# A change to a kernel

A Trainium2 kernel in raw Bass. Each change is traced through the code before it is run; then its result is given, and at the end why.

## The inputs

From the reference program:

~~~python
kernel_name = 'mk_gnn_resnorm_d4_gnn_r32_0b03c5'
~~~

The reference program's inputs, by name, type and shape:

~~~text
x: float32 [3125, 16]
src: int32 [100000]
dst: int32 [100000]
edge_attr_16: float32 [100000, 16]
edge_attr_2: float32 [100000, 2]
edge_attr_3: float32 [100000, 3]
edge_attr_48: float32 [100000, 48]
L1_gnn_fc0_w1: float32 [48, 48]
L1_gnn_fc0_b1: float32 [48]
L1_gnn_fc0_w2: float32 [48, 320]
L1_gnn_fc0_b2: float32 [320]
L1_gnn_fc1_w1: float32 [48, 48]
L1_gnn_fc1_b1: float32 [48]
L1_gnn_fc1_w2: float32 [48, 320]
L1_gnn_fc1_b2: float32 [320]
L1_gnn_bn0_gs: float32 [16]
L1_gnn_bn0_bs: float32 [16]
L1_gnn_bn0_gv: float32 [4]
L1_gnn_bn1_gs: float32 [16]
L1_gnn_bn1_bs: float32 [16]
L2_gnn_W_enet: float32 [2, 256]
L2_gnn_b_enet: float32 [256]
L2_gnn_W_root: float32 [16, 16]
L2_gnn_bias: float32 [16]
L2_gnn_gamma: float32 [16]
L2_gnn_beta: float32 [16]
L3_gnn_W1: float32 [16, 16]
L3_gnn_b1: float32 [16]
L3_gnn_W2: float32 [16, 16]
L3_gnn_b2: float32 [16]
~~~

## The kernel

This version passes the check below. Parts that the changes do not touch are left out, as marked.

~~~python
from contextlib import ExitStack
import concourse.bass as bass
from concourse import mybir
ALU = mybir.AluOpType
ACT = mybir.ActivationFunctionType
AX = mybir.AxisListType
F32 = mybir.dt.float32
BF16 = mybir.dt.bfloat16
F16 = mybir.dt.float16
I32 = mybir.dt.int32
F32R = mybir.dt.float32r
RMAX = bass.bass_isa.ReduceOp.max
P = 128
N = 3125
E = 100000
D = 16
NB = -(-N // P)
NP_ = NB * P
T = 8
SUP = T * P
NSUP = 98
EP = NSUP * SUP
PAIRS = NSUP // 2
EK = 48
NV = 4
MJ = D + NV
MF = D + 3 * NV
EPS = 1e-5
DUMP = NP_ - 1
NC = 5
NH = NB // NC
CW = NC * P
MP = [2 * (MF + 1), 2 * D]
QUADS = PAIRS // 2
GW = NH * 3 * D
AW = NH * D
ABANK = 512 // AW
BIAS = NB - 1
assert PAIRS % 2 == 1 and NSUP % 2 == 0 and EP >= E and NP_ > N
def repeat(ap, axis, n):
    wide = ap.unsqueeze(axis)
    shape = list(wide.shape)
    shape[axis] = n
    return wide.broadcast_to(shape)
def build(nc, a):
    with ExitStack() as ctx:
        def sb(name, shape, dt=F32):
            return ctx.enter_context(nc.sbuf_tensor(name, shape, dt))
        def sem(name):
            return ctx.enter_context(nc.semaphore(name))
        with nc.sbuf_tensor("big", [P, 2, T, NH * MP[0]], F32R) as big, nc.sbuf_tensor("oh5", [P, 2, T, CW], F32R) as oh5:
            pass
        oht = sb("oht", [P, 2, NC, SUP], BF16)
        mk = sb("mk", [P, 2, T, GW], BF16)
        sb("rest", [P, 2 * T * (NH * MP[0] + CW) - NC * SUP - T * GW])
        dst_i = sb("dst_i", [P, NSUP, T], I32)
        dst_f = sb("dst_f", [P, NSUP, T])
        src_i = sb("src_i", [P, NSUP, T], I32)
        src_f = sb("src_f", [P, NSUP, T])
        src_h = sb("src_h", [P, NSUP, T])
        src_v = sb("src_v", [P, NSUP, T])
        src_n = sb("src_n", [P, NSUP, T])
        rhat = sb("rhat", [P, NSUP, T, 3])
        rn = sb("rn", [P, NSUP, T])
# ... lines 65 to 68 left out
        rsq = xtf[:, 0:NSUP * T * 3]
        iota_f = sb("iota_f", [P, NP_])
        pid_i = sb("pid_i", [P, 1], I32)
        pid_f = sb("pid_f", [P, 1])
        ident = sb("ident", [P, P])
        ones = sb("ones", [P, P])
        zeros = sb("zeros", [P, 512], BF16)
        mask = sb("mask", [P, NB])
# ... lines 77 to 91 left out
        oh_h = sb("oh_h", [P, 2, T, NH])
        eat = sb("eat", [P, 2, SUP])
        ht = sb("ht", [P, 2, SUP])
        idx = sb("idx", [P, 2, T], I32)
        gb = sb("gb", [P, 2, T, 32])
        vb = eat[:, :, 0:SUP // 2].bitcast(F16)
        pid_c = sb("pid_c", [P, NC])
        vprod = sb("vprod", [P, T, NV, 3])
# ... lines 100 to 104 left out
        tabb = sb("tabb", [P, NB, 3, D], BF16)
        w1 = [sb(f"w1_{l}", [P, P]) for l in range(2)]
        b1 = [sb(f"b1_{l}", [EK, 1]) for l in range(2)]
        w2 = [sb(f"w2_{l}", [P, MJ * D]) for l in range(2)]
        par = sb("par", [P, 9, D])
# ... lines 110 to 118 left out
        row_v = accf[:, SUP:SUP + SUP // 2].bitcast(F16)
        row_f = ht[0:NSUP, 0, :]
        row_h = ht[0:NSUP, 1, :]
        t1 = sb("t1", [P, NB, 32])
        t2 = sb("t2", [P, NB, 32])
# ... lines 124 to 138 left out
        ps = ctx.enter_context(nc.psum_tensor("ps", [P, 8, 512], F32))
        psf = ps[:, :, :].rearrange("p b n -> p (b n)")
        TBANK = [0, 1, 2, 3, 4, 6, 7]
# ... lines 142 to 153 left out
        s_str = sem("s_str")
        s_sts = sem("s_sts")
# ... lines 156 to 184 left out
        mk_used = {p: sem(f"mk_used{p}") for p in (3, 4)}
        eat_in = [[sem(f"eat_in{l}_{b}") for b in range(2)] for l in range(2)]
        h_mm = [sem(f"h_mm{l}") for l in range(2)]
        h_act = [sem(f"h_act{l}") for l in range(2)]
        w_mm = [sem(f"w_mm{l}") for l in range(2)]
        p_done = [sem(f"p_done{l}") for l in range(2)]
        r_done = [sem(f"r_done{l}") for l in range(2)]
        q_done = [sem(f"q_done{l}") for l in range(2)]
        m_hi = [sem(f"m_hi{l}") for l in range(2)]
        m_lo = [sem(f"m_lo{l}") for l in range(2)]
        l_done = [sem(f"l_done{l}") for l in range(2)]
        a_abs = [sem(f"a_abs{l}") for l in range(2)]
        a_done = [sem(f"a_done{l}") for l in range(2)]
        o_done = [sem(f"o_done{l}") for l in range(2)]
        sc_mm = [sem(f"sc_mm{l}") for l in range(2)]
        vp_done = sem("vp_done")
        vh_done = sem("vh_done")
        vl_done = sem("vl_done")
        tabs = [nc.dram_tensor(f"table{p}", (NP_, w), F32, kind="Internal").ap()
                for p, w in enumerate([D, MF, D, 3 * D // 2, 3 * D // 2])]
        tabw = [D, MF, D, 3 * D // 2, 3 * D // 2]
        vtab = nc.dram_tensor("vtab", (NSUP, SUP), F16, kind="Internal").ap()
# ... lines 207 to 216 left out
        WIN = {0: 0, 2: 1, 3: 2, 4: 3}
        def load_window(eng, s):
            word = eng.value_load(win[0:1, bass.ds(s, 1)], min_val=0, max_val=(1 << 23) - 1)
            lo = eng.snap(word & 31, min_val=0, max_val=NB - 1)
            hi = eng.snap((word >> 5) & 31, min_val=1, max_val=NB)
            off = eng.snap(word >> 10, min_val=0, max_val=4096)
            return lo, hi, off
        @block.sync
        def _(sp):
# ... lines 226 to 232 left out
            for l in range(2):
                sp.dma_start(w1[l][0:EK, :], a[f"w1_{l}"]).then_inc(s_par, 16)
                sp.dma_start(b1[l][:, :], a[f"b1_{l}"].rearrange("(k o) -> k o", o=1)).then_inc(s_par, 16)
                sp.dma_start(w2[l][0:EK + 1, :], a[f"w2_{l}"]).then_inc(s_par, 16)
            sp.dma_start(wst[0:2 * D, :], a["w_enet"]).then_inc(s_par, 16)
            sp.dma_start(wst[2 * D:3 * D, :], a["b_enet"]).then_inc(s_par, 16)
            sp.dma_start(wst[3 * D:4 * D, :], a["w_root"]).then_inc(s_par, 16)
            sp.dma_start(gw1[:, :], a["gw1"]).then_inc(s_par, 16)
            sp.dma_start(gw2[:, :], a["gw2"]).then_inc(s_par, 16)
            for i, n in enumerate(["gs0", "bs0", "gv0", "gs1", "bs1", "bias", "gamma", "beta", "gb1"]):
                k = a[n].shape[0]
                sp.dma_start(par[:, i, 0:k], a[n].rearrange("(o k) -> o k", o=1).broadcast_to([P, k])).then_inc(s_par, 16)
            sp.dma_start(c2[:, :], a["gb2"].rearrange("(o k) -> o k", o=1).broadcast_to([P, D])).then_inc(s_par, 16)
            sp.wait_ge(s_rowv, 1)
            sp.dma_start(vtab, row_v).then_inc(s_vtab, 16)
            with sp.Fori(0, PAIRS) as i:
                for b in range(2):
                    sp.wait_ge(ea_lo, i * 2 + b + 1)
                    sp.dma_start(ea16[:, b, :, :].rearrange("p t f -> p (t f)"),
                                 e16[bass.ds(i * 2 + b, 1), :, :].rearrange("o p f -> p (o f)")).then_inc(ea_in[b], 16)
            def store_table(p):
                sp.wait_ge(s_tabr, p + 1)
                rows = tab[:, :, 0:tabw[p]] if p < 3 else tabbf
                sp.dma_start(tabs[p].rearrange("(q p) f -> p q f", p=P), rows).then_inc(s_tab, 16)
            def load_idx(p, b, s):
                sp.dma_start(idx[:, b, :], gidxv[p][bass.ds(s, 1), :, :].rearrange("o p t -> p (o t)")).then_inc(idx_in[p][b], 16)
            def load_eat(l, b, s):
                sp.wait_ge(h_mm[l], s * 2 + 1)
                sp.dma_start(eat[0:EK, b, :], a["eat"][bass.ds(s, 1), :, :].rearrange("o k n -> k (o n)")).then_inc(eat_in[l][b], 16)
            for p in range(3):
                store_table(p)
                for b in range(2):
                    if p < 2:
                        load_eat(p, b, b)
                    load_idx(p, b, b)
                with sp.Fori(1, PAIRS) as i:
                    for b in range(2):
                        if p < 2:
                            load_eat(p, b, i * 2 + b)
                        sp.wait_ge(g_in[p][b], i * 16 * T)
                        load_idx(p, b, i * 2 + b)
            def load_vb(p, k, s):
                sp.dma_start(vb[:, k, :], vtab[bass.ds(s, 1), :].broadcast_to([P, SUP])).then_inc(vb_in[p][k], 16)
            def refill(p, i, k):
                sp.wait_ge(g_in[p][k], i * 16 * T)
                load_idx(p, k, i * 4 + 2 * k)
                sp.wait_ge(oht_done[p], (i * 2 + k - 1) * NC)
                load_vb(p, k, i * 4 + 2 * k + 1)
            for p in (3, 4):
                store_table(p)
                for k in range(2):
                    load_vb(p, k, 2 * k + 1)
                    load_idx(p, k, 2 * k)
                with sp.Fori(1, QUADS) as i:
                    for k in range(2):
                        refill(p, i, k)
                refill(p, QUADS, 0)
            sp.wait_ge(s_fin, 1)
            full = N // P
            sp.dma_start(a["out"][0:full * P, :].rearrange("(q p) f -> p q f", p=P), x[:, 0:full, :]).then_inc(s_out, 16)
            sp.dma_start(a["out"][full * P:N, :], x[0:N - full * P, full, :]).then_inc(s_out, 16)
            sp.wait_ge(s_out, 32)
            sp.wait_ge(s_tab, 16 * 5)
        @block.gpsimd
        def _(pool):
            nc.gpsimd.iota(iota_i[:, :], [[1, NP_]], base=0, channel_multiplier=0).then_inc(s_iota, 1)
# ... lines 299 to 308 left out
            def gather(p, b, seen):
                pool.sem_inc(s_zero, 1)
                pool.wait_ge(idx_in[p][b], seen * 16)
                pool.sem_inc(s_zero, 1)
                for t in range(T):
                    nc.gpsimd.indirect_dma_start(
                        out=gb[:, b, t, 0:tabw[p]], out_offset=None, in_=tabs[p],
                        in_offset=bass.IndirectOffsetOnAxis(ap=idx[:, b, t:t + 1], axis=0)).then_inc(g_in[p][b], 16)
            for p in range(3):
                pool.wait_ge(s_tab, 16 * (p + 1))
                with pool.Fori(0, PAIRS) as i:
                    for b in range(2):
                        s = i * 2 + b
                        if p < 2:
                            pool.wait_ge(p_done[p], s * T + 1)
                        else:
                            pool.wait_ge(vp_done, s * 3 + 1)
                        gather(p, b, i + 1)
            for p in (3, 4):
                def gather_pair(i, k):
                    pool.wait_ge(g_used[p], i * 2 + k + 1)
                    gather(p, k, i + 1)
# ... lines 331 to 333 left out
                        gather_pair(i, k)
                gather_pair(QUADS, 0)
        @block.scalar
        def _(act):
            taken = [0]
            def root(out, in_):
                act.wait_ge(s_sqi, taken[0] + 1)
                nc.scalar.activation(out, in_, ACT.Sqrt).then_inc(s_sqo, 1)
                taken[0] += 1
            def node_root():
                root(r1_root[:, :], r1[:, :])
            def stat_root():
                root(sv_root[:, :], sv[:, 0:D])
            root(rn_root, rn[:, :, :].rearrange("p s t -> p (s t)"))
            with act.Fori(0, PAIRS) as i:
                for b in range(2):
                    act.wait_ge(ea_in[b], (i + 1) * 16)
                    act.wait_ge(row_used[0], i * 2 + b + 1)
                    nc.scalar.activation(vals[:, b, :, 0:D], ea16[:, b, :, :], ACT.Copy).then_inc(ea_cp, 1)
            act.wait_ge(s_par, 16 * 21)
            node_root()
            node_root()
            for l in range(2):
                act.sem_inc(a_done[l], 2)
                with act.Fori(0, PAIRS) as i:
                    for b in range(2):
                        s = i * 2 + b
                        def hidden(c):
                            act.wait_ge(h_mm[l], s * 2 + c + 4)
                            if c == 0:
                                act.wait_ge(w_mm[l], s * T + 1)
                            nc.scalar.activation(ht[0:EK, b, c * 512:(c + 1) * 512], ps[0:EK, 5, :], ACT.Relu,
                                                 bias=b1[l][:, 0:1]).then_inc(h_act[l], 1)
                        def source_onehots(g):
                            act.wait_ge(sc_mm[l], s * T + 7 + 4 * g)
                            for t in range(g * 4, g * 4 + 4):
                                nc.scalar.activation(oh5[:, b, t, :], iota_f[:, 0:CW], ACT.Abs,
                                                     bias=src_n[:, bass.ds(s, 1), t]).then_inc(a_abs[l], 1)
                            act.wait_ge(a_abs[l], s * T + g * 4 + 4)
                            nc.scalar.activation(oh5[:, b, g * 4:g * 4 + 4, :], oh5[:, b, g * 4:g * 4 + 4, :].bitcast(F32),
                                                 ACT.Relu, bias=ones[:, 0:1], scale=-1.0).then_inc(a_done[l], 1)
                        hidden(0)
                        source_onehots(0)
                        hidden(1)
                        source_onehots(1)
                stat_root()
                if l == 0:
                    stat_root()
                else:
                    node_root()
            with act.Fori(0, PAIRS) as i:
                for b in range(2):
                    s = i * 2 + b
                    act.wait_ge(vp_done, s * 3 + 7)
                    act.wait_ge(row_used[1], s + 1)
                    nc.scalar.activation(v96[:, b, :, 0, :], v48[:, b, :, :], ACT.Copy).then_inc(vh_done, 1)
            stat_root()
            node_root()
            for k in range(2):
                act.wait_ge(s_thi, k + 1)
                nc.scalar.activation(hh[:, :, :], t1[:, :, 0:D], ACT.Tanh).then_inc(s_th, 1)
            node_root()
        @block.tensor
        def _(pe):
            def zero_bank(bk):
                return nc.tensor.matmul(ps[:, bk, :], zeros[:, 0:P], zeros[:, :], start=True, stop=False, skip_group_check=True)
            def window_matmuls(w, s, rhs_of, out_of):
                lo, hi, off = load_window(pe, s)
                with pe.Fori(lo, hi) as c:
                    c = nc.s_assert_within(c, 0, NB - 1, skip_runtime_bounds_check_because="a block index out of the window table")
                    for h in range(2):
                        pe.wait_ge(oh_ready[w][h], off + c + 1)
                        for u in range(T // 2):
                            mm = nc.tensor.matmul(out_of(c), (oh_r if w < 2 else oh_b)[:, h, u, :], rhs_of(h * (T // 2) + u),
                                                  start=False, stop=False, skip_group_check=True)
                        mm.then_inc(oh_used[w][h], 1)
            def partition_sum(k):
                pe.wait_ge(s_str, k + 1)
                nc.tensor.matmul(ps[:, 5, 0:32], ones[:, :], stat[:, :], start=True, stop=True,
                                 skip_group_check=True).then_inc(s_sts, 1)
            def node_product(k, rows, wts):
                K = wts.shape[0]
                pe.wait_ge(s_nmi, k + 1)
                for q in range(NB):
                    tr = nc.tensor.transpose(ps[0:K, TBANK[q // 4], (q % 4) * P:(q % 4 + 1) * P], rows(q), ident[:, :])
                tr.then_inc(s_nmt, 1)
                pe.wait_ge(s_nmc, (k + 1) * 7)
                for q in range(NB):
                    mm = nc.tensor.matmul(ps[:, 5, 64 + q * D:64 + (q + 1) * D], xt[0:K, q, :], wts,
                                          start=True, stop=True, skip_group_check=True)
                mm.then_inc(s_nmo, 1)
            pe.wait_ge(s_setup, 1)
# ... lines 426 to 433 left out
            with pe.Fori(0, PAIRS) as i:
                for b in range(2):
                    s = i * 2 + b
                    pe.wait_ge(ea_cp, s + 1)
                    pe.wait_ge(ea_lo, s + 3)
                    window_matmuls(0, s, lambda t: vals[:, b, t, :], lambda c: psf[:, bass.ds(c * 64, 2 * (D + 1))])
                    nc.tensor.matmul(ps[:, 6, 0:32], zeros[:, 0:P], zeros[:, 0:32], start=True, stop=True)\
                        .then_inc(row_used[0], 1)
            nc.tensor.matmul(ps[:, 6, 0:32], zeros[:, 0:P], zeros[:, 0:32], start=True, stop=True).then_inc(s_accd, 1)
            for l in range(2):
                W = NH * MP[l]
                pe.wait_ge(s_node, l + 1)
                pe.sem_inc(h_mm[l], 3)
                pe.sem_inc(w_mm[l], 9)
                pe.sem_inc(sc_mm[l], 9)
                for bk in range(5):
                    zero_bank(bk)
                def scatter_tile(s, b, t):
                    if t < 2:
                        b, t = b, t + T - 2
                        pe.wait_ge(o_done[l], s * 4 + 1)
                    else:
                        b, t = 1 - b, t - 2
                        if t % 2 == 0:
                            pe.wait_ge(o_done[l], s * 4 + t // 2 + 2)
                        if t % 4 == 0:
                            pe.wait_ge(a_done[l], s * 2 + t // 4 + 1)
                    for c in range(NC):
                        out = ps[:, c, 0:W] if l == 0 else ps[:, c // 3, (c % 3) * W:(c % 3 + 1) * W]
                        mm = nc.tensor.matmul(out, oh5[:, b, t, c * P:(c + 1) * P], big[:, b, t, 0:W],
                                              start=False, stop=False, skip_group_check=True)
                    mm.then_inc(sc_mm[l], 1)
                with pe.Fori(0, PAIRS) as i:
                    for b in range(2):
                        s = i * 2 + b
                        def hidden(c):
                            pe.wait_ge(h_act[l], s * 2 + c + 1)
                            nc.tensor.matmul(ps[:, 5, :], w1[l][:, :], eat[:, b, c * 512:(c + 1) * 512],
                                             start=True, stop=True).then_inc(h_mm[l], 1)
                        pe.wait_ge(eat_in[l][b], (i + 1) * 16)
                        hidden(0)
                        for t in range(T):
                            if t == 2:
                                hidden(1)
                            if t % 4 == 0:
                                pe.wait_ge(h_act[l], s * 2 + t // 4 + 2)
                            pe.wait_ge(p_done[l], s * T + t + 8)
                            nc.tensor.matmul(ps[:, 6 + t % 2, 0:MJ * D], ht[:, b, t * P:(t + 1) * P],
                                             w2[l][:, :], start=True, stop=True).then_inc(w_mm[l], 1)
                            scatter_tile(s, b, t)
                for t in range(T):
                    scatter_tile(NSUP, 0, t)
                for t in range(2):
                    scatter_tile(NSUP + 1, 1, t)
                nc.tensor.matmul(ps[:, 7, 0:32], zeros[:, 0:P], zeros[:, 0:32], start=True, stop=True).then_inc(s_accd, 1)
                if l == 0:
                    for k in range(3):
                        partition_sum(k)
                else:
                    for k in range(3, 5):
                        partition_sum(k)
            pe.wait_ge(s_node, 3)
            for bk in range(7):
                zero_bank(bk)
            with pe.Fori(0, PAIRS) as i:
                for b in range(2):
                    s = i * 2 + b
                    pe.wait_ge(vl_done, s + 3)
                    window_matmuls(1, s, lambda t: v96[:, b, t, :, :].rearrange("p k f -> p (k f)"),
                                   lambda c: psf[:, bass.ds(c * 128, 6 * D)])
                    nc.tensor.matmul(ps[:, 7, 0:32], zeros[:, 0:P], zeros[:, 0:32], start=True, stop=True)\
                        .then_inc(row_used[1], 1)
            nc.tensor.matmul(ps[:, 7, 0:32], zeros[:, 0:P], zeros[:, 0:32], start=True, stop=True).then_inc(s_accd, 1)
            node_product(0, lambda q: acc[:, q, :], wst[:, :])
            for k in range(5, 7):
                partition_sum(k)
            node_product(1, lambda q: x[:, q, :], gw1[:, :])
            for p in (3, 4):
                w = p - 1
# ... lines 513 to 517 left out
                def sums_of(c):
                    at = pe.snap(c * AW + ((c * 43) >> 8) * (512 - ABANK * AW), min_val=0, max_val=5 * 512 - AW)
                    return at
                def gather_tiles(j, k, g):
# ... lines 522 to 526 left out
                    for u in range(2):
                        e = (2 * g + u) * P
                        for c in range(NC):
                            mm = nc.tensor.matmul(ps[:, 5 + g % 3, u * GW:(u + 1) * GW], oht[:, k, c, e:e + P],
                                                  tabc[:, c, :, :], start=(c == 0), stop=(c == NC - 1),
                                                  skip_group_check=True)
                    mm.then_inc(gm_done[p], 1)
                def idle_matmul():
                    return nc.tensor.matmul(ps[:, 4, 480:512], zeros[:, 0:P], zeros[:, 0:32], start=False, stop=False,
                                            skip_group_check=True)
                def step(j, i, k, ahead):
                    s = i * 4 + 2 * k
                    pe.wait_ge(g_in[p][k], (i + 1) * 16 * T)
                    conv_windows(w, s, lambda t: [gb[:, k, t, 0:3 * D // 2].bitcast(BF16)], 3 * D)
                    idle_matmul().then_inc(g_used[p], 1)
                    gather_tiles(j, k, 3)
                    pe.wait_ge(mk_done[p], j * 4 + 9)
                    conv_windows(w, s + 1, lambda t: [mk[:, k, t, n * AW:(n + 1) * AW] for n in range(3)], AW)
                    idle_matmul().then_inc(mk_used[p], 1)
                    if ahead:
                        for g in range(3):
                            gather_tiles(j + 1, 1 - k, g)
                def conv_windows(w, s, parts_of, width):
                    lo, hi, off = load_window(pe, s)
                    with pe.Fori(lo, hi) as c:
                        c = nc.s_assert_within(c, 0, NB - 1, skip_runtime_bounds_check_because="a block index out of the window table")
                        at = sums_of(c)
                        for h in range(2):
                            pe.wait_ge(oh_ready[w][h], off + c + 1)
                            for u in range(T // 2):
                                for part in parts_of(h * (T // 2) + u):
                                    mm = nc.tensor.matmul(psf[:, bass.ds(at, width)], oh_b[:, h, u, :], part,
                                                          start=False, stop=False, skip_group_check=True)
                            mm.then_inc(oh_used[w][h], 1)
                for g in range(3):
                    gather_tiles(0, 0, g)
                with pe.Fori(0, QUADS) as i:
                    for k in range(2):
                        step(i * 2 + k, i, k, True)
                step(PAIRS - 1, QUADS, 0, False)
                idle_matmul().then_inc(s_accd, 1)
# ... lines 568 to 570 left out
        def _(dve):
            V = nc.vector
            chain = [0]
            def link(ins):
                chain[0] += 1
                ins.then_inc(s_dve, 1)
                dve.wait_ge(s_dve, chain[0])
            def bc(ap, n):
                return repeat(ap, len(ap.shape), n)
            roots = [2]
            def square_root(v, root, tmp, k):
                dve.wait_ge(s_sqo, k)
                link(V.tensor_scalar(tmp, root, 1e-30, None, ALU.max))
                link(V.reciprocal(tmp, tmp))
                link(V.tensor_tensor(tmp, tmp, v, ALU.mult))
                link(V.tensor_tensor(root, root, tmp, ALU.add))
                link(V.tensor_scalar(root, root, 0.5, None, ALU.mult))
# ... lines 588 to 658 left out
            def window_onehots(w, s):
                lo, hi, off = load_window(dve, s)
                with dve.Fori(lo, hi) as c:
                    c = nc.s_assert_within(c, 0, NB - 1, skip_runtime_bounds_check_because="a block index out of the window table")
                    for h in range(2):
                        dve.wait_ge(oh_used[w][h], off + c + 1)
                        d = dst_f[:, bass.ds(s, 1), h * 4:h * 4 + 4].rearrange("p o t -> p (o t)")
                        cols = repeat(iota_f[:, bass.ds(c * P, P)], 1, T // 2)
                        V.tensor_tensor((oh_r if w < 2 else oh_b)[:, h, :, :], bc(d, P), cols, ALU.is_equal).then_inc(oh_ready[w][h], 1)
            def one_sup(ap3, s):
                return ap3[:, bass.ds(s, 1), :].rearrange("p o t -> p (o t)")
            with dve.Fori(0, PAIRS) as i:
                for b in range(2):
                    s = i * 2 + b
                    window_onehots(0, s)
            def layer_norm(xx):
                link(V.tensor_reduce(r1[:, :], xx, AX.X, ALU.add))
                link(V.tensor_scalar(r1[:, :], r1[:, :], 1.0 / D, None, ALU.mult))
                link(V.tensor_tensor(xx, xx, bc(r1[:, :], D), ALU.subtract))
                link(V.tensor_tensor(t2[:, :, 0:D], xx, xx, ALU.mult))
                link(V.tensor_reduce(r1[:, :], t2[:, :, 0:D], AX.X, ALU.add))
                roots[0] += 1
                V.tensor_scalar(r1[:, :], r1[:, :], 1.0 / D, EPS, ALU.mult, ALU.add).then_inc(s_sqi, 1)
                square_root(r1[:, :], r1_root[:, :], r1_t[:, :], roots[0])
                link(V.reciprocal(r1[:, :], r1_root[:, :]))
                link(V.tensor_tensor(xx, xx, bc(r1[:, :], D), ALU.mult))
            def clear_scatter():
                link(V.memset(big[:, 0, T - 2:T, :].bitcast(F32), 0.0))
                link(V.memset(oh5[:, 0, T - 2:T, :].bitcast(F32), 0.0))
                link(V.memset(oh5[:, 1, :, :].bitcast(F32), 0.0))
                link(V.memset(oh_h[:, 1, :, :], 0.0))
                link(V.memset(msg[:, 1, :, :], 0.0))
            stats = [0]
            def node_sum(src, n):
                V.tensor_reduce(stat[:, 0:n], src.rearrange("p q f -> p f q"), AX.X, ALU.add).then_inc(s_str, 1)
                stats[0] += 1
                dve.wait_ge(s_sts, stats[0])
            def over_nodes(ap, f):
                return repeat(ap, 1, NB)
            def batch_norm(xx, g, b_):
                node_sum(xx, D)
                link(V.tensor_scalar(sm[:, 0:D], ps[:, 5, 0:D], 1.0 / N, None, ALU.mult))
                link(V.tensor_tensor(xx, xx, over_nodes(sm[:, 0:D], D), ALU.subtract))
                link(V.tensor_tensor(xx, xx, bc(mask[:, :], D), ALU.mult))
                link(V.tensor_tensor(t2[:, :, 0:D], xx, xx, ALU.mult))
                node_sum(t2[:, :, 0:D], D)
                roots[0] += 1
                V.tensor_scalar(sv[:, 0:D], ps[:, 5, 0:D], 1.0 / N, EPS, ALU.mult, ALU.add).then_inc(s_sqi, 1)
                square_root(sv[:, 0:D], sv_root[:, :], sv_t[:, :], roots[0])
                link(V.reciprocal(sv[:, 0:D], sv_root[:, :]))
# ... lines 709 to 714 left out
            a0 = psf[:, 0:NB * 64].rearrange("p (q f) -> p q f", f=64)
            V.tensor_scalar(r1[:, :], a0[:, :, D], 1.0, None, ALU.add).then_inc(s_sqi, 1)
            square_root(r1[:, :], r1_root[:, :], r1_t[:, :], 2)
            link(V.reciprocal(dinv[:, :], r1_root[:, :]))
            link(V.tensor_scalar(rcd[:, :], a0[:, :, D], 1.0, None, ALU.max))
            link(V.reciprocal(rcd[:, :], rcd[:, :]))
            link(V.tensor_copy(t1[:, :, 0:D], a0[:, :, 0:D]))
            link(V.tensor_tensor(t1[:, :, 0:D], t1[:, :, 0:D], a0[:, :, D + 1:2 * D + 1], ALU.add))
            link(V.tensor_tensor(t1[:, :, 0:D], t1[:, :, 0:D], bc(rcd[:, :], D), ALU.mult))
            link(V.tensor_tensor(x[:, :, :], x[:, :, :], t1[:, :, 0:D], ALU.add))
            layer_norm(x[:, :, :])
            V.tensor_copy(tab[:, :, 0:D], x[:, :, :]).then_inc(s_tabr, 1)
            clear_scatter()
            dve.sem_inc(s_node, 1)
            for l in range(2):
                p = l
                dve.sem_inc(h_act[l], 1)
                dve.sem_inc(p_done[l], 9)
                dve.sem_inc(r_done[l], 2)
                dve.sem_inc(o_done[l], 1)
                dve.sem_inc(m_lo[l], 1)
                dve.sem_inc(l_done[l], 1)
                if l == 0:
                    dve.sem_inc(q_done[l], 1)
                W = MF if l == 0 else D
                L = W + 1 if l == 0 else W
                I_, J_ = (D, MJ) if l == 0 else (MJ, D)
                m0 = NV if l == 0 else 0
                def split_messages(s, b):
                    dve.wait_ge(r_done[l], s * 4 + 2)
                    if l == 0:
                        dve.wait_ge(q_done[l], s + 1)
                    dve.wait_ge(o_done[l], s * 4 + 1)
                    V.tensor_copy(parts[l][:, b, :, 0:W], msg[:, b, :, m0:m0 + W]).then_inc(m_hi[l], 1)
                def low_messages(s, b):
                    dve.wait_ge(m_hi[l], s + 1)
                    V.tensor_tensor(parts[l][:, b, :, L:L + W], msg[:, b, :, m0:m0 + W],
                                    parts[l][:, b, :, 0:W].bitcast(F32), ALU.subtract).then_inc(m_lo[l], 1)
                def spread_messages(s, b, g):
                    if g == 0:
                        dve.wait_ge(l_done[l], s + 1)
                        dve.wait_ge(m_lo[l], s + 2)
                        dve.wait_ge(sc_mm[l], s * T + 1)
                    if g == 3:
                        dve.wait_ge(sc_mm[l], s * T + 3)
                    V.tensor_tensor(big[:, b, 2 * g:2 * g + 2, 0:NH * MP[l]].rearrange("p t (h f) -> p t h f", h=NH),
                                    repeat(parts[l][:, b, 2 * g:2 * g + 2, :].bitcast(F32), 2, NH),
                                    bc(oh_h[:, b, 2 * g:2 * g + 2, :], MP[l]), ALU.mult).then_inc(o_done[l], 1)
                with dve.Fori(0, PAIRS) as i:
                    for b in range(2):
                        s = i * 2 + b
                        rh = rhat[:, bass.ds(s, 1), :, :].rearrange("p o t c -> p (o t) c")
                        dve.wait_ge(g_in[p][b], (i + 1) * 16 * T)
                        if l == 1:
                            V.tensor_tensor(vprod[:, :, :, :], gb[:, b, :, 0:12].rearrange("p t (j c) -> p t j c", c=3),
                                            repeat(rh, 2, NV), ALU.mult).then_inc(q_done[l], 1)
                            dve.wait_ge(q_done[l], s * 2 + 1)
                            V.tensor_reduce(gb[:, b, :, 28:32], vprod[:, :, :, :], AX.X, ALU.add).then_inc(q_done[l], 1)
                            dve.wait_ge(q_done[l], s * 2 + 2)
                        def reduce_pair(g):
                            pv = prod[:, (2 * g) % 4:(2 * g) % 4 + 2, :].rearrange("p t (i j) -> p t i j", j=J_)
                            dve.wait_ge(p_done[l], s * T + 2 * g + 11)
                            if g == 0:
                                dve.wait_ge(m_lo[l], s + 1)
                            V.tensor_reduce(msg[:, b, 2 * g:2 * g + 2, 0:J_], pv.rearrange("p t i j -> p t j i"),
                                            AX.X, ALU.add).then_inc(r_done[l], 1)
                        for t in range(T):
                            dve.wait_ge(w_mm[l], s * T + t + 10)
                            if t % 2 == 0:
                                dve.wait_ge(r_done[l], s * 4 + t // 2 + 1)
                            xin = gb[:, b, t, 0:D] if l == 0 else gb[:, b, t, 12:32]
                            wv = ps[:, 6 + t % 2, 0:MJ * D].rearrange("p (i j) -> p i j", j=J_)
                            pv = prod[:, t % 4, :].rearrange("p (i j) -> p i j", j=J_)
                            V.tensor_tensor(pv, wv, bc(xin, J_), ALU.mult).then_inc(p_done[l], 1)
                            if t % 2 == 0 and t > 0:
                                reduce_pair(t // 2 - 1)
                            if t == 0:
                                split_messages(s, 1 - b)
                            if t == 1:
                                low_messages(s, 1 - b)
                            if t % 2 == 1:
                                spread_messages(s, 1 - b, t // 2)
                        dve.wait_ge(o_done[l], s * 4 + 5)
                        V.tensor_tensor(oh_h[:, b, :, :], bc(one_sup(src_h, s), NH), repeat(iota_f[:, 0:NH], 1, T),
                                        ALU.is_equal).then_inc(l_done[l], 1)
                        reduce_pair(3)
                        if l == 0:
                            dve.wait_ge(r_done[l], s * 4 + 6)
                            V.tensor_tensor(msg[:, b, :, MJ:MJ + 12].rearrange("p t (j c) -> p t j c", c=3),
                                            bc(msg[:, b, :, 0:NV], 3), repeat(rh, 2, NV),
                                            ALU.mult).then_inc(q_done[l], 1)
                split_messages(NSUP, 1)
                low_messages(NSUP, 1)
                for g in range(4):
                    spread_messages(NSUP, 1, g)
                dve.wait_ge(s_accd, l + 2)
                if l == 0:
                    t1c = t1[:, :, :].rearrange("p (h c) f -> p h c f", c=NC)
                    rcc = rcs[:, :].rearrange("p (h c) -> p h c", c=NC)
                    for c in range(NC):
                        av = ps[:, c, 0:NH * MP[0]].rearrange("p (h f) -> p h f", h=NH)
                        link(V.tensor_scalar(rcc[:, :, c], av[:, :, MF], 1.0, None, ALU.max))
                        link(V.tensor_copy(t1c[:, :, c, 0:MF], av[:, :, 0:MF]))
                        link(V.tensor_tensor(t1c[:, :, c, 0:MF], t1c[:, :, c, 0:MF], av[:, :, MF + 1:2 * MF + 1], ALU.add))
                    link(V.reciprocal(rcs[:, :], rcs[:, :]))
                    link(V.tensor_tensor(rcs[:, :], rcs[:, :], mask[:, :], ALU.mult))
                    link(V.tensor_tensor(t1[:, :, 0:MF], t1[:, :, 0:MF], bc(rcs[:, :], MF), ALU.mult))
                    link(V.tensor_scalar(tab[:, :, 12:MF], t1[:, :, 0:D], 0.25, None, ALU.mult))
                    link(V.tensor_scalar(tab[:, :, 0:12], t1[:, :, D:MF], 0.25 * 3.0 ** 0.5, None, ALU.mult))
                    batch_norm(tab[:, :, 12:MF], GS0, BS0)
                    link(V.tensor_tensor(t2[:, :, 0:12], tab[:, :, 0:12], tab[:, :, 0:12], ALU.mult))
                    node_sum(t2[:, :, 0:12], 12)
                    link(V.tensor_copy(sm[:, 0:12], ps[:, 5, 0:12]))
                    link(V.tensor_reduce(sv[:, 0:NV], sm[:, 0:12].rearrange("p (j c) -> p j c", c=3), AX.X, ALU.add))
                    roots[0] += 1
# ... lines 830 to 836 left out
                    dve.sem_inc(s_node, 1)
                else:
                    t1c = t1[:, :, :].rearrange("p (h c) f -> p h c f", c=NC)
                    for c in range(NC):
                        W5 = NH * MP[1]
                        av = ps[:, c // 3, (c % 3) * W5:(c % 3 + 1) * W5].rearrange("p (h f) -> p h f", h=NH)
                        link(V.tensor_copy(t1c[:, :, c, 0:D], av[:, :, 0:D]))
                        link(V.tensor_tensor(t1c[:, :, c, 0:D], t1c[:, :, c, 0:D], av[:, :, D:2 * D], ALU.add))
                    link(V.tensor_tensor(t1[:, :, 0:D], t1[:, :, 0:D], bc(rcs[:, :], D), ALU.mult))
                    link(V.tensor_scalar(t1[:, :, 0:D], t1[:, :, 0:D], float(MJ) ** -0.5, None, ALU.mult))
                    batch_norm(t1[:, :, 0:D], GS1, BS1)
                    link(V.tensor_tensor(x[:, :, :], x[:, :, :], t1[:, :, 0:D], ALU.add))
                    layer_norm(x[:, :, :])
                    dve.wait_ge(s_tab, 32)
# ... lines 851 to 853 left out
            def node_product(K):
                k = products[0]
                products[0] += 1
                dve.wait_ge(s_nmt, k + 1)
                for j in range(7):
                    n = min(4, NB - 4 * j)
                    V.tensor_copy(xt[0:K, 4 * j:4 * j + n, :],
                                  ps[0:K, TBANK[j], 0:n * P].rearrange("k (n c) -> k n c", c=P)).then_inc(s_nmc, 1)
                dve.wait_ge(s_nmo, k + 1)
                return ps[:, 5, 64:64 + NB * D].rearrange("p (q f) -> p q f", f=D)
            def scaled_table(res):
                link(V.tensor_tensor(tab[:, :, 0:D], res, bc(dinv[:, :], D), ALU.mult))
                link(V.tensor_copy(tabb[:, :, 0, :], tab[:, :, 0:D]))
                link(V.tensor_tensor(t2[:, :, 0:D], tab[:, :, 0:D], tabb[:, :, 0, :], ALU.subtract))
                link(V.tensor_copy(tabb[:, :, 1, :], t2[:, :, 0:D]))
                link(V.tensor_tensor(t2[:, :, 0:D], t2[:, :, 0:D], tabb[:, :, 1, :], ALU.subtract))
                chain[0] += 1
                V.tensor_copy(tabb[:, :, 2, :], t2[:, :, 0:D]).then_inc(s_dve, 1)
                dve.wait_ge(s_dve, chain[0])
                dve.sem_inc(s_tabr, 1)
            def edge_network():
                dve.sem_inc(vp_done, 4)
                dve.sem_inc(vl_done, 2)
                with dve.Fori(0, PAIRS) as i:
                    for b in range(2):
# ... lines 879 to 881 left out
                        for k in range(2):
                            ek = ea2[:, bass.ds(s, 1), :, k].rearrange("p o t -> p (o t)")
                            V.tensor_tensor(v48[:, b, :, k * D:(k + 1) * D], gb[:, b, :, 0:D], bc(ek, D),
                                            ALU.mult).then_inc(vp_done, 1)
# ... lines 886 to 891 left out
            def convolution(p):
                w = p - 1
                dve.sem_inc(g_used[p], 2)
                dve.sem_inc(mk_done[p], 5)
                def source_onehots(j, i, k):
                    s = i * 4 + 2 * k + 1
                    dve.wait_ge(mk_done[p], j * 4 + 1)
                    V.tensor_tensor(oh_h[:, k, :, :], bc(one_sup(src_h, s), NH), repeat(iota_f[:, 0:NH], 1, T),
                                    ALU.is_equal).then_inc(hh_done[p], 1)
                    dve.wait_ge(gm_done[p], j * 4 + 1)
                    dve.wait_ge(vb_in[p][k], (i + 1) * 16)
                    for c in range(NC):
                        V.tensor_scalar(oht[:, k, c, :], vb[:, k, :], pid_c[:, c:c + 1], None,
                                        ALU.is_equal).then_inc(oht_done[p], 1)
                def step(j, i, k, ahead):
                    s = i * 4 + 2 * k
# ... lines 908 to 923 left out
            for p in range(2, 5):
# ... lines 925 to 950 left out
                else:
# ... lines 952 to 958 left out
                    V.tensor_tensor(t1[:, :, 0:D], t2[:, :, 0:D],
                                    over_nodes(par[:, C1, :] if p == 3 else c2[:, :], D), ALU.add).then_inc(s_thi, 1)
                    dve.wait_ge(s_th, p - 2)
                    if p == 3:
# ... lines 963 to 971 left out
def kernel(**inputs):
# ... lines 973 to 977 left out
    def pad_rows(v, n, fill=0):
        out = np.full((n,) + v.shape[1:], fill, v.dtype)
        out[:v.shape[0]] = v
        return out
# ... lines 982 to 998 left out
        w1 = np.zeros((EK, P), np.float32)
# ... lines 1000 to 1013 left out
    for name, v in arrays.items():
        v = np.ascontiguousarray(v)
        feeds[f"in_{name}"] = v
        aps[name] = nc.dram_tensor(f"in_{name}", v.shape, mb.dt.from_np(v.dtype), kind="ExternalInput").ap()
    aps["out"] = nc.dram_tensor("out_x", (N, D), mb.dt.float32, kind="ExternalOutput").ap()
# ... lines 1019 to 1022 left out
~~~

## The check

Each version is built for the chip and then run in the instruction-level simulator with its race detector on. The run must end, and the outputs must be finite and agree with the reference within bounds. A version can fail by a data race, a semaphore race, a deadlock, NaN or inf, wrong values, a read of memory that it has not written, or a refusal by the build. The simulator fills memory that was never written with NaN and refuses most reads of bytes that still belong to an earlier tile.

## Change 1, to the kernel above

~~~diff
--- before.py
+++ after.py
@@ -30,6 +30,7 @@
 NC = 5
 NH = NB // NC
 CW = NC * P
+AT = 7
 MP = [2 * (MF + 1), 2 * D]
 QUADS = PAIRS // 2
 GW = NH * 3 * D
@@ -256,8 +257,8 @@
                 sp.dma_start(tabs[p].rearrange("(q p) f -> p q f", p=P), rows).then_inc(s_tab, 16)
             def load_idx(p, b, s):
                 sp.dma_start(idx[:, b, :], gidxv[p][bass.ds(s, 1), :, :].rearrange("o p t -> p (o t)")).then_inc(idx_in[p][b], 16)
-            def load_eat(l, b, s):
-                sp.wait_ge(h_mm[l], s * 2 + 1)
+            def load_eat(l, b, s, n=None):
+                sp.wait_ge(h_mm[l], (s if n is None else n) * 2 + 1)
                 sp.dma_start(eat[0:EK, b, :], a["eat"][bass.ds(s, 1), :, :].rearrange("o k n -> k (o n)")).then_inc(eat_in[l][b], 16)
             for p in range(3):
                 store_table(p)
@@ -271,6 +272,8 @@
                             load_eat(p, b, i * 2 + b)
                         sp.wait_ge(g_in[p][b], i * 16 * T)
                         load_idx(p, b, i * 2 + b)
+                if p < 2:
+                    load_eat(p, 0, NSUP - 1, NSUP)
             def load_vb(p, k, s):
                 sp.dma_start(vb[:, k, :], vtab[bass.ds(s, 1), :].broadcast_to([P, SUP])).then_inc(vb_in[p][k], 16)
             def refill(p, i, k):
@@ -355,27 +358,29 @@
             node_root()
             for l in range(2):
                 act.sem_inc(a_done[l], 2)
+                def hidden(s, b, c):
+                    act.wait_ge(h_mm[l], s * 2 + c + 4)
+                    if c == 0:
+                        act.wait_ge(w_mm[l], s * T + 1)
+                    nc.scalar.activation(ht[0:EK, b, c * 512:(c + 1) * 512], ps[0:EK, 5, :], ACT.Relu,
+                                         bias=b1[l][:, 0:1]).then_inc(h_act[l], 1)
+                def source_onehots(s, b, t0, t1):
+                    act.wait_ge(sc_mm[l], s * T + t1 + 3)
+                    for t in range(t0, t1):
+                        nc.scalar.activation(oh5[:, b, t, :], iota_f[:, 0:CW], ACT.Abs,
+                                             bias=src_n[:, bass.ds(s, 1), t]).then_inc(a_abs[l], 1)
+                    act.wait_ge(a_abs[l], s * AT + t1)
+                    nc.scalar.activation(oh5[:, b, t0:t1, :], oh5[:, b, t0:t1, :].bitcast(F32),
+                                         ACT.Relu, bias=ones[:, 0:1], scale=-1.0).then_inc(a_done[l], 1)
+                hidden(0, 0, 0)
+                hidden(0, 0, 1)
                 with act.Fori(0, PAIRS) as i:
                     for b in range(2):
                         s = i * 2 + b
-                        def hidden(c):
-                            act.wait_ge(h_mm[l], s * 2 + c + 4)
-                            if c == 0:
-                                act.wait_ge(w_mm[l], s * T + 1)
-                            nc.scalar.activation(ht[0:EK, b, c * 512:(c + 1) * 512], ps[0:EK, 5, :], ACT.Relu,
-                                                 bias=b1[l][:, 0:1]).then_inc(h_act[l], 1)
-                        def source_onehots(g):
-                            act.wait_ge(sc_mm[l], s * T + 7 + 4 * g)
-                            for t in range(g * 4, g * 4 + 4):
-                                nc.scalar.activation(oh5[:, b, t, :], iota_f[:, 0:CW], ACT.Abs,
-                                                     bias=src_n[:, bass.ds(s, 1), t]).then_inc(a_abs[l], 1)
-                            act.wait_ge(a_abs[l], s * T + g * 4 + 4)
-                            nc.scalar.activation(oh5[:, b, g * 4:g * 4 + 4, :], oh5[:, b, g * 4:g * 4 + 4, :].bitcast(F32),
-                                                 ACT.Relu, bias=ones[:, 0:1], scale=-1.0).then_inc(a_done[l], 1)
-                        hidden(0)
-                        source_onehots(0)
-                        hidden(1)
-                        source_onehots(1)
+                        source_onehots(s, b, 0, 4)
+                        hidden(s + 1, 1 - b, 0)
+                        source_onehots(s, b, 4, AT)
+                        hidden(s + 1, 1 - b, 1)
                 stat_root()
                 if l == 0:
                     stat_root()
@@ -463,24 +468,26 @@
                         mm = nc.tensor.matmul(out, oh5[:, b, t, c * P:(c + 1) * P], big[:, b, t, 0:W],
                                               start=False, stop=False, skip_group_check=True)
                     mm.then_inc(sc_mm[l], 1)
+                def hidden(s, b, n, c):
+                    if c == 0:
+                        pe.wait_ge(eat_in[l][b], n * 16)
+                    pe.wait_ge(h_act[l], s * 2 + c + 1)
+                    nc.tensor.matmul(ps[:, 5, :], w1[l][:, :], eat[:, b, c * 512:(c + 1) * 512],
+                                     start=True, stop=True).then_inc(h_mm[l], 1)
+                hidden(0, 0, 1, 0)
+                hidden(0, 0, 1, 1)
                 with pe.Fori(0, PAIRS) as i:
                     for b in range(2):
                         s = i * 2 + b
-                        def hidden(c):
-                            pe.wait_ge(h_act[l], s * 2 + c + 1)
-                            nc.tensor.matmul(ps[:, 5, :], w1[l][:, :], eat[:, b, c * 512:(c + 1) * 512],
-                                             start=True, stop=True).then_inc(h_mm[l], 1)
-                        pe.wait_ge(eat_in[l][b], (i + 1) * 16)
-                        hidden(0)
                         for t in range(T):
-                            if t == 2:
-                                hidden(1)
                             if t % 4 == 0:
                                 pe.wait_ge(h_act[l], s * 2 + t // 4 + 2)
                             pe.wait_ge(p_done[l], s * T + t + 8)
                             nc.tensor.matmul(ps[:, 6 + t % 2, 0:MJ * D], ht[:, b, t * P:(t + 1) * P],
                                              w2[l][:, :], start=True, stop=True).then_inc(w_mm[l], 1)
                             scatter_tile(s, b, t)
+                            if t in (3, 5):
+                                hidden(s + 1, 1 - b, i + 1 + b, t // 2 - 1)
                 for t in range(T):
                     scatter_tile(NSUP, 0, t)
                 for t in range(2):
@@ -752,7 +759,7 @@
                                     parts[l][:, b, :, 0:W].bitcast(F32), ALU.subtract).then_inc(m_lo[l], 1)
                 def spread_messages(s, b, g):
                     if g == 0:
-                        dve.wait_ge(l_done[l], s + 1)
+                        dve.wait_ge(l_done[l], s * 2 + 1)
                         dve.wait_ge(m_lo[l], s + 2)
                         dve.wait_ge(sc_mm[l], s * T + 1)
                     if g == 3:
@@ -792,6 +799,10 @@
                                 split_messages(s, 1 - b)
                             if t == 1:
                                 low_messages(s, 1 - b)
+                            if t == 4:
+                                dve.wait_ge(sc_mm[l], s * T + 11)
+                                V.tensor_scalar(oh5[:, b, AT, :], iota_f[:, 0:CW], src_v[:, bass.ds(s, 1), AT], None,
+                                                ALU.is_equal).then_inc(l_done[l], 1)
                             if t % 2 == 1:
                                 spread_messages(s, 1 - b, t // 2)
                         dve.wait_ge(o_done[l], s * 4 + 5)
~~~

### Trace

1. Hunks in order.
- `AT = 7`: a new constant, the number of source one-hot tiles per super built by ACT.
- SP: `load_eat` takes an optional `n`, and one more load goes into `eat[:, 0]` on `eat_in[l][0]` after each loop with p < 2.
- ACT: `hidden` runs one super ahead (`ht`, PSUM bank 5, `h_mm`, `w_mm`, `h_act`), with a prologue for super 0. `source_onehots` covers tiles 0..3 and 4..6 of `oh5` (`sc_mm`, `a_abs`, `a_done`).
- PE: a `hidden` prologue, then `hidden(s + 1, ...)` after t = 3 and t = 5.
- DVE: the `l_done` wait becomes `s * 2 + 1`.
- DVE: at t = 4 a `tensor_scalar` writes `oh5[:, b, 7, :]` and increments `l_done`.

2. SP loads. `h_mm` is seeded with 3, and hidden(s, c) brings it to 2s+c+4. `load_eat` for super s waits for 2s+1, which is hidden(s-2, 1) complete: 3+2(s-2)+2 = 2s+1. The extra load waits for 2·98+1 = 197 = hidden(96, 1), the last reader of buffer 0. It copies super 97's data, so the DRAM index stays within 0..97. PE's counts: b=0 reads buffer 1 with n = i+1, and b=1 reads buffer 0 with n = i+2. At i=48, n = 50, and buffer 0 receives 49+1 loads, so 800 is reached exactly.

3. Can SP reach those loads in time? PE at s=0, t=3 needs eat 1, issued before the SP loop. PE at s=1, t=3 needs eat 2, whose wait is `h_mm` ≥ 5, met by the PE prologue. Eat 3 waits for 7, hidden(1, 1), issued at s=0, t=5, after SP has also waited for `g_in[0][0]` ≥ 128. That gather needs `p_done` ≥ 1, and the seed is 9. For the extra load, SP first waits for gather 95, long before PE reaches s=97. No cycle here.

4. Bank 5 inside the loop. `h_act` is seeded with 1, and relu(s, c) brings it to 2s+c+2. PE's `pe.wait_ge(h_act[l], s * 2 + c + 1)` asks for every earlier relu. For hidden(1, 0) at s=0 it asks for 3, which is relu(0, 1) done. The product at t=0 waits for 2s+2, relu(s, 0); t=4 waits for 2s+3, relu(s, 1). Both are the right reads of `ht`.

5. Is `ht[1 - b]` free when ACT writes super s+1? ACT waits `w_mm` ≥ 8(s+1)+1, and the seed is 9, so 8s products are complete. These are supers 0..s-1, so super s-1, the former user of that buffer, has finished. For s+1 = 98 the wait is 785, 776 products, met before super 97 begins.

6. Order on ACT. It does one-hots(s, 0..3), relu(s+1, 0), one-hots(s, 4..6), relu(s+1, 1). relu(s+1, 0) needs PE past t=3 of s; PE there needs `a_done` ≥ 2s+1 for super s-1, produced one trip earlier. PE at t=5 waits for relu(s+1, 0), which depends on nothing later. At t=6 PE's tile 4 needs `a_done` 2s+2, also from super s-1. At s=0 the two seeded units serve 1 and 2. No deadlock.

7. `oh5` counts. The scatter of super m, tile τ has zero-based index 8m+10+τ. For the old tile of super s-2, `sc_mm` with seed 9 reaches 8s+4+τ. ACT waits `s * T + t1 + 3`: τ=3 gives 8s+7, and τ=6 gives 8s+10. DVE waits 8s+11 for τ=7. `a_abs` totals 7 per super, so `s * AT + t1` is exact. At s=0 the second group needs one scatter, which reads the zeroed tile 6 first. DVE at t=4 has already waited for the fifth product of the super, ahead of which the scatter of t=1 was issued on PE. All close.

8. Who orders DVE's tile 7 before PE reads it? `l_done` is seeded with 1 and gets two increments per super, the tile-7 write and `oh_h`. `spread_messages(s, 1 - b, 0)` at t=1 waits for 2s+1, which is all of super s-1, before super s adds any. PE's tile 7 of super s-2 waits `o_done` ≥ 4s+1, so it follows all those spreads. The final `spread_messages(NSUP, 1, 0)` waits 197 = 1+2·98. This holds.

9. Operand of the new write. `iota_f` is F32 in SBUF, the scalar is a [P, 1] column of `src_v`, and the output is F32R in SBUF, the same kind of output as `oh_r`. All start at partition 0, so no two SBUF inputs lie in different quadrants. The lines filling `src_v` are left out (they fall outside the printed part), so its values are not judged; use of `row_v` with `pid_c` fits a column index within 0..639.

10. The tail. The last trip, s=97, adds hidden(98, 0, n=50, c) on PE, and ACT runs relu(98, 0) and relu(98, 1), both reading `ps[0:EK, 5, :]`. Who waits for relu(98, 1)? It brings `h_act` to 199. PE's largest wait is hidden(98, 1): 98·2+1+1 = 198, which covers only relu(98, 0). The product waits stop at 97·2+3 = 197. Formerly the last relu was (97, 1), value 197, and the product wait covered it.

11. Could another semaphore cover it? PE's last `a_done` wait is 98·2+2 = 198, raised by one-hots(97, 4..6), which ACT issues before relu(98, 1). PE then issues `s_accd`, DVE waits `s_accd` ≥ l+2, and `batch_norm` begins with `node_sum`, which raises `s_str`. PE's `partition_sum(0)` waits only for `s_str` ≥ 1 and writes `ps[:, 5, 0:32]`. No printed link in this chain comes from ACT after relu(98, 1). The first one is `s_sqo` from `stat_root`, taken by DVE in `square_root`, after both node sums. The left-out part of `batch_norm` comes after that and cannot help.

12. So relu(98, 1), a read of partitions 0..47, bank 5, columns 0..511, and the PE write of columns 0..31 of that bank have nothing ordering them. DVE's read of `ps[:, 5, 0:D]` is likewise unordered with it in the same bank. The Trainium skill's page on PSUM asks for semaphore guards by bank and quadrant; independent engines' program orders give none. The overrun relu is normally long finished in time, since DVE still has messages to spread, so values should be right. Layer 1 repeats the pattern with `partition_sum(3)`.

13. Weighing. The rotated loop's counts, the extra load and the DVE tile all close. The unguarded last relu on bank 5 against `partition_sum(0)` is structural and missing on every schedule, and is met first at the end of layer 0. The forecast is a data race report. A pass is left only if the detector goes by actual overlap in time.

Verdict before the run: it fails with a data race (chance of passing: 8 in 100).

### Result

The version failed with a data race.

~~~text
PsumBankConflict: PSUM bank conflict (core 0): PE WRITE(ps) and the earlier Activation READ(ps) both use PSUM bank 5, partitions 0-31, and nothing orders them: the earlier instruction is Activation instruction #1181 and engine PE is only synchronized with Activation instructions through #1180.
Prior Instruction I-1051 : ACT Activation wait:S[h_mm0]>=R[Activation_tmp_1048] out=[dt.float32@ht_set+512:[[2048, 48], [1, 512]]] in=[dt.float32@ps_set+2560:[[4096, 48], [1, 512]], dt.float32@b1_0_set:[[1, 48], [1, 1]], 1, 0] func=ActivationFunctionType.Relu  update:S[h_act0]++1
Current Instruction I-1728 :  PE Matmult wait:S[s_str]>=1 out=[dt.float32@ps_set+2560:[[4096, 128], [1, 32]]] in=[dt.float32@stat_set:[[32, 128], [1, 32]], dt.float32@ones_set:[[128, 128], [1, 128]]] start_tensor_calc=True stop_tensor_calc=True tile_size=(128, 128) tile_position=(0, 0)  update:S[s_sts]++1
~~~

## Trying a fix

Steps 10 to 12 found this: Activation #1181 is relu(98, 1), the bank 5 reader that raises `h_act0` to 199, and PE, at `partition_sum(0)` waiting on `s_str`, is synchronized only through #1180. PE must wait for 199 in each layer's tail.

~~~diff
--- before.py
+++ after.py
@@ -493,4 +493,5 @@
                 for t in range(2):
                     scatter_tile(NSUP + 1, 1, t)
+                pe.wait_ge(h_act[l], NSUP * 2 + 3)
                 nc.tensor.matmul(ps[:, 7, 0:32], zeros[:, 0:P], zeros[:, 0:32], start=True, stop=True).then_inc(s_accd, 1)
                 if l == 0:
~~~

The wait asks for 199: one seed plus 99 supers of two relus. The last relu needs `h_mm` at 201, which is 3 plus 198 hidden products, all issued before the wait, so no cycle arises. Being inside the layer loop, it also guards `partition_sum(3)`, and DVE's reads of bank 5 follow through `s_sts`. The remaining risk is a value fault in `src_v` or a later conflict hidden so far; a pass is more likely. Chance of passing: 87 in 100.

The patched version passed the check.

The run confirms that the wait for 199 orders PE behind the last relu in both layers and that no other fault shows in the simulator; the patched version was not run on a chip. It cures the fault and keeps the whole change. What it gives up is PE's freedom to end a layer before ACT finishes relu(98, 1), whose result nobody reads; for relu(98, 0) PE already waited at hidden(98, 1). Leaving out `hidden` for super 98 on PE and ACT, together with SP's extra load, which would then have nothing waiting for it, would be another place to mend; this was not run.

## Why change 1 failed

Two engines that use one PSUM bank and quadrant need an order between them, reads included; the rule is the one on the Trainium skill's PSUM page. Formerly the last relu was (97, 1), and PE's product wait at t=4 covered it.

On a chip an overlap raises `PSUM_COLLISION`. The relu's result in `ht` is never used, and DVE's remaining work makes an overlap unlikely; not run.

The trace in hindsight. Steps 10 to 12 decided it, and they hold; the relu's output at `ht` offset 512 is buffer 0, c = 1. The patched version, which adds only the wait, settles the eat loads, the `oh5` counts, the two `l_done` increments per super and the contents of `src_v` (left open in step 9 over left-out lines), as far as the simulator can. The repetition in layer 1 and DVE's bank-5 read were not reported separately; the same wait, inside the layer loop, covers both.

To carry over. When a pipelined stage is moved one iteration ahead, list its surplus last instance and find what orders it before another engine's next use of the same PSUM bank and quadrant, and before any conflicting use of the other buffers it touches. Here the consumers that used to supply that order do not exist for the extra iteration.
